# Attention-output evacuation moved from the Vector engine to the Scalar engine, with the per-head tensor-engine schedule re-interleaved

A Trainium2 kernel in raw Bass, reviewed for correctness before it was run.

## The reference

~~~python
import numpy as np
import jax
import jax.numpy as jnp
def _softmax(x, axis=-1):
    return jax.nn.softmax(x, axis=axis)
def _gelu(x):
    return jax.nn.gelu(x, approximate=True)
def _silu(x):
    return jax.nn.silu(x)
def _sigmoid(x):
    return jax.nn.sigmoid(x)
def _layernorm(x, axis=-1, eps=1e-05):
    m = jnp.mean(x, axis=axis, keepdims=True)
    v = jnp.var(x, axis=axis, keepdims=True)
    return (x - m) / jnp.sqrt(v + eps)
def _scatter_add(tgt, idx, src, axis=0):
    return tgt.at[idx].add(src)
def _segment_sum(src, seg, n):
    return jax.ops.segment_sum(src, seg, n)
kernel_name = 'mk_perceiver_d1_seqx_r4_891283'
def setup_inputs(seed: int=0):
    np.random.seed(seed)
    _w = jnp.asarray
    def _rec_inputs():
        import jax
        import jax.numpy as jnp
        _rk = jax.random.key(seed)
        x = -0.0003929 + 0.9999 * jax.random.normal(jax.random.fold_in(_rk, 1), (1, 256, 512), jnp.float32)
        _lenS = 256 - jax.random.randint(jax.random.fold_in(_rk, 7), (1,), 0, max(1, 256 // 4) + 1, jnp.int32)
        _lenS2 = 4096 - jax.random.randint(jax.random.fold_in(_rk, 8), (1,), 0, max(1, 4096 // 4) + 1, jnp.int32)
        _ctx_2048P = jax.random.normal(jax.random.fold_in(_rk, 11), (1, 16, 512), jnp.float32)
        _ctx_2048c = jax.random.dirichlet(jax.random.fold_in(_rk, 511), 0.3 * jnp.ones((16,), jnp.float32), (1, 4096))
        _ctx_2048t = jnp.einsum('bsk,bkd->bsd', _ctx_2048c, _ctx_2048P)
        _ctx_2048t = _ctx_2048t * jax.lax.rsqrt(jnp.mean(jnp.square(_ctx_2048t)) + 1e-12) * 0.953939
        ctx_2048 = -0.000514642 + 1.00011 * (_ctx_2048t + 0.3 * jax.random.normal(jax.random.fold_in(_rk, 611), (1, 4096, 512), jnp.float32))
        return (x, ctx_2048)
    x, ctx_2048 = _rec_inputs()
    def _L0_xattn_setup():
        import jax, jax.numpy as jnp
        import numpy as np
        NUM_HEADS = 16
        def _qdq(x):
            s = jnp.maximum(jnp.max(jnp.abs(x), axis=-1, keepdims=True) / 127.0, 1e-08)
            return jnp.clip(jnp.round(x / s), -127.0, 127.0) * s
        key = jax.random.key(seed)
        ks = jax.random.split(key, 8)
        B, N, M, D = (2, 1024, 128, 512)
        w_std = 0.02
        return {'x': jax.random.normal(ks[0], (B, N, D), jnp.float32), 'cond': jax.random.normal(ks[1], (B, M, D), jnp.float32), 'wq': jax.random.normal(ks[2], (D, D), jnp.float32) * w_std, 'bq': jax.random.normal(ks[3], (D,), jnp.float32) * w_std, 'wkv': jax.random.normal(ks[4], (2 * D, D), jnp.float32) * w_std, 'bkv': jax.random.normal(ks[5], (2 * D,), jnp.float32) * w_std, 'wp': jax.random.normal(ks[6], (D, D), jnp.float32) * w_std, 'bp': jax.random.normal(ks[7], (D,), jnp.float32) * w_std}
    _L0_xattn_all = _L0_xattn_setup()
    _L0_xattn_in = {k: v for k, v in _L0_xattn_all.items() if k in ('wq', 'bq', 'wkv', 'bkv', 'wp', 'bp')}
    del _L0_xattn_all
    def _L0_attn_setup():
        import jax, jax.numpy as jnp
        import numpy as np
        B, S, HID = (1, 1024, 512)
        NH, NKV, D = (16, 4, 128)
        QPG = NH // NKV
        GROUP = (QPG + 2) * D
        TOTAL = NKV * GROUP
        key = jax.random.key(seed)
        k0, k1, k2 = jax.random.split(key, 3)
        x = jax.random.normal(k0, (B, S, HID), dtype=jnp.float32)
        weight_qkv = jax.random.normal(k1, (TOTAL, HID), dtype=jnp.float32) * 0.02
        weight_proj = jax.random.normal(k2, (HID, NH * D), dtype=jnp.float32) * 0.02
        return {'x': x, 'weight_qkv': weight_qkv, 'weight_proj': weight_proj}
    _L0_attn_all = _L0_attn_setup()
    _L0_attn_in = {k: v for k, v in _L0_attn_all.items() if k in ('weight_qkv', 'weight_proj')}
    del _L0_attn_all
    def _L0_ffn_setup():
        import jax, jax.numpy as jnp
        import numpy as np
        HIDDEN = 512
        INTER = 2048
        BATCH, LOCAL_SEQ = (2, 1024)
        key = jax.random.key(seed)
        k1, k2, k3 = jax.random.split(key, 3)
        h_shard = jax.random.normal(k1, (BATCH, LOCAL_SEQ, HIDDEN), dtype=jnp.float32)
        w_gate_up = jax.random.normal(k2, (2 * INTER, HIDDEN), dtype=jnp.float32) * 0.02
        w_down = jax.random.normal(k3, (HIDDEN, INTER), dtype=jnp.float32) * 0.02
        return {'h_shard': h_shard, 'w_gate_up': w_gate_up, 'w_down': w_down}
    _L0_ffn_all = _L0_ffn_setup()
    _L0_ffn_in = {k: v for k, v in _L0_ffn_all.items() if k in ('w_gate_up', 'w_down')}
    del _L0_ffn_all
    return {'x': x, 'ctx_2048': ctx_2048, 'L0_xattn_wq': _L0_xattn_in['wq'], 'L0_xattn_bq': _L0_xattn_in['bq'], 'L0_xattn_wkv': _L0_xattn_in['wkv'], 'L0_xattn_bkv': _L0_xattn_in['bkv'], 'L0_xattn_wp': _L0_xattn_in['wp'], 'L0_xattn_bp': _L0_xattn_in['bp'], 'L0_attn_weight_qkv': _L0_attn_in['weight_qkv'], 'L0_attn_weight_proj': _L0_attn_in['weight_proj'], 'L0_ffn_w_gate_up': _L0_ffn_in['w_gate_up'], 'L0_ffn_w_down': _L0_ffn_in['w_down']}
def reference(x, ctx_2048, L0_xattn_wq, L0_xattn_bq, L0_xattn_wkv, L0_xattn_bkv, L0_xattn_wp, L0_xattn_bp, L0_attn_weight_qkv, L0_attn_weight_proj, L0_ffn_w_gate_up, L0_ffn_w_down):
    import jax
    import jax.numpy as jnp
    def _L0_xattn_ref(x, cond, wq, bq, wkv, bkv, wp, bp):
        import jax, jax.numpy as jnp
        import numpy as np
        NUM_HEADS = 16
        def _qdq(x):
            s = jnp.maximum(jnp.max(jnp.abs(x), axis=-1, keepdims=True) / 127.0, 1e-08)
            return jnp.clip(jnp.round(x / s), -127.0, 127.0) * s
        B, N, C = x.shape
        M = cond.shape[1]
        H = NUM_HEADS
        Dh = C // H
        q = _qdq(x) @ _qdq(wq).T + bq
        kv = cond @ wkv.T + bkv
        k, v = jnp.split(kv, 2, axis=-1)
        q = q.reshape(B, N, H, Dh)
        k = k.reshape(B, M, H, Dh)
        v = v.reshape(B, M, H, Dh)
        scale = 1.0 / np.sqrt(Dh)
        attn = jax.nn.softmax(jnp.einsum('bnhd,bmhd->bhnm', q, k) * scale, axis=-1)
        o = jnp.einsum('bhnm,bmhd->bnhd', attn, v).reshape(B, N, C)
        out = _qdq(o) @ _qdq(wp).T + bp
        return out
    def _L0_attn_ref(x, weight_qkv, weight_proj):
        import jax, jax.numpy as jnp
        import numpy as np
        B, S, HID = (1, 1024, 512)
        NH, NKV, D = (16, 4, 128)
        QPG = NH // NKV
        GROUP = (QPG + 2) * D
        TOTAL = NKV * GROUP
        b, s, _ = x.shape
        qkv = jnp.einsum('bsh,ph->bsp', x, weight_qkv).reshape(b, s, NKV, GROUP)
        q = qkv[..., :QPG * D].reshape(b, s, NKV, QPG, D)
        k = qkv[..., QPG * D:(QPG + 1) * D]
        v = qkv[..., (QPG + 1) * D:]
        scale = 1.0 / jnp.sqrt(jnp.float32(D))
        scores = jnp.einsum('bsgqd,btgd->bgqst', q, k) * scale
        causal = jnp.tril(jnp.ones((s, s), dtype=bool))
        scores = jnp.where(causal, scores, jnp.finfo(scores.dtype).min)
        attn = jax.nn.softmax(scores, axis=-1)
        out = jnp.einsum('bgqst,btgd->bsgqd', attn, v)
        out = out.reshape(b, s, NH * D)
        return jnp.einsum('bse,he->bsh', out, weight_proj)
    def _L0_ffn_ref(h_shard, w_gate_up, w_down):
        import jax, jax.numpy as jnp
        import numpy as np
        HIDDEN = 512
        INTER = 2048
        BATCH, LOCAL_SEQ = (2, 1024)
        batch, local_seq, hidden = h_shard.shape
        gate_up = jnp.einsum('bsh,oh->bso', h_shard, w_gate_up)
        gate, up = jnp.split(gate_up, 2, axis=-1)
        h = jax.nn.silu(gate) * up
        out = jnp.einsum('bsi,hi->bsh', h, w_down)
        return out
    x = x + _L0_xattn_ref(_layernorm(x, axis=-1), ctx_2048, L0_xattn_wq, L0_xattn_bq, L0_xattn_wkv, L0_xattn_bkv, L0_xattn_wp, L0_xattn_bp)
    x = x + _L0_attn_ref(_layernorm(x, axis=-1), L0_attn_weight_qkv, L0_attn_weight_proj)
    x = x + _L0_ffn_ref(_layernorm(x, axis=-1), L0_ffn_w_gate_up, L0_ffn_w_down)
    return x
_drawn_inputs = setup_inputs
def setup_inputs(seed=0):
    import zlib
    import numpy as np
    out = dict(_drawn_inputs(seed))
    spreads = {}
    factors = {'L0_xattn_wq': 7.764, 'L0_xattn_bq': 64.0, 'L0_xattn_bkv': 5.427, 'L0_xattn_bp': 2.67}
    for name, (base, spread) in spreads.items():
        noise = np.random.default_rng([zlib.crc32(name.encode()), seed]).standard_normal(out[name].shape)
        drawn = base * np.exp(spread * noise) if base else spread * noise
        out[name] = jnp.asarray(drawn.astype(out[name].dtype))
    for name, factor in factors.items():
        out[name] = (out[name] * factor).astype(out[name].dtype)
    return out
~~~

## The kernel before

This version passed the check below.

Parts that the change does not touch are left out, as marked.

~~~python
from contextlib import ExitStack
import numpy as np
import concourse.bass as bass
from concourse import mybir
F32 = mybir.dt.float32
F32R = mybir.dt.float32r
BF16 = mybir.dt.bfloat16
ALU = mybir.AluOpType
ACT = mybir.ActivationFunctionType
AX = mybir.AxisListType
P = 128
N = 256
NT = N // P
D = 512
KT = D // P
M = 4096
H = 16
DH = D // H
HPG = P // DH
SPLIT_ROWS = 3 * DH
MAX_ROWS = 2
MT = M // P
CHUNKS = MT // 4
CW = 4 * N
XSCALE = float(DH) ** -0.5
NKV = 4
QPG = 4
HD = 128
SSCALE = float(HD) ** -0.5
MASKED = -3.0e38
MAGIC = 12582912.0
QMAX = 127.0
QMIN_SCALE = 1e-8
EPS = 1e-5
CTX0 = 2
NCTX = M // D
SK = CTX0 + NCTX
SV = SK + 1
SQ0 = SK + 2
FF0 = SQ0 + 2 * NKV
FF_UNITS = 4
NSTREAM = FF0 + 3 * FF_UNITS
# ... lines 43 to 54 left out
def positive(value):
    return not isinstance(value, int) or value > 0
def wait(eng, sem, value):
    if positive(value):
        eng.wait_ge(sem, value)
def perceiver(nc, x_in, stream, wq_in, wp_in, bias_cols, bias_rows, out):
    with ExitStack() as ctx:
        def sem(name):
            return ctx.enter_context(nc.semaphore(name))
        def sb(name, shape, dt, scope=None):
            return (scope or ctx).enter_context(nc.sbuf_tensor(name, shape, dt))
        kh_dram = nc.dram_tensor("kh_scratch", [D, M], F32, kind="Internal").ap()
        kl_dram = nc.dram_tensor("kl_scratch", [D, M], F32, kind="Internal").ap()
        qh_dram = nc.dram_tensor("qh_scratch", [D, N], F32, kind="Internal").ap()
        ql_dram = nc.dram_tensor("ql_scratch", [D, N], F32, kind="Internal").ap()
# ... lines 70 to 101 left out
        with ExitStack() as ab:
# ... lines 103 to 119 left out
            with ExitStack() as b:
                k_stack = [sb(f"k_stack{i}", [P, M], F32R, b) for i in range(2)]
                p_ring = sb("p_ring", [P, 4, CW], F32, b)
                v_head = [sb(f"v_head{i}", [P, MT, DH + 1], F32, b) for i in range(2)]
                q_max = [sb(f"q_max{i}", [P, N], F32R, b) for i in range(2)]
                q_stack = [sb(f"q_stack{i}", [P, N], F32R, b) for i in range(2)]
                o_t = sb("o_t", [P, N], F32, b)
        with ExitStack() as cd:
            f_ring.append(sb("f_ring2", [P, KT, D], F32, cd))
# ... lines 129 to 152 left out
        ps = ctx.enter_context(nc.psum_tensor("ps", [P, 8, 512], F32))
# ... lines 154 to 160 left out
        w_used = sem("w_used")
        consts_ready = sem("consts_ready")
        pool_order, dve_order = sem("pool_order"), sem("dve_order")
        dve_order_b, dve_order_c, dve_order_d = sem("dve_order_b"), sem("dve_order_c"), sem("dve_order_d")
        var_ready, rstd_ready = sem("var_ready"), sem("rstd_ready")
        quant_ready, tr_done, tr_evac = sem("quant_ready"), sem("tr_done"), sem("tr_evac")
        diag_ready, row_done, row_evac = sem("diag_ready"), sem("row_done"), sem("row_evac")
        q_done, qh_ready, ql_ready = sem("q_done"), sem("qh_ready"), sem("ql_ready")
        q_stored = sem("q_stored")
        v_done, v_evac = sem("v_done"), sem("v_evac")
        k_done, kh_evac, kl_evac = sem("k_done"), sem("kh_evac"), sem("kl_evac")
        k_stored = [sem(f"k_stored{g}") for g in range(KT)]
        ks_loaded = [[sem(f"ks_loaded{i}_{q}") for q in range(4)] for i in range(2)]
        qm_loaded = [sem(f"qm_loaded{i}") for i in range(2)]
        qs_loaded = [sem(f"qs_loaded{i}") for i in range(2)]
        ones_set = sem("ones_set")
        max_done, max_read = sem("max_done"), sem("max_read")
        negm_ready, mrow_done, mrow_ready = sem("negm_ready"), sem("mrow_done"), sem("mrow_ready")
        s_done, exp_done, pv_done = sem("s_done"), sem("exp_done"), sem("pv_done")
        vh_ready, ot_evac, merge_done, o_done = sem("vh_ready"), sem("ot_evac"), sem("merge_done"), sem("o_done")
        proj_done, x_added = sem("proj_done"), sem("x_added")
        xhat_ready, xt_done, xth_ready, xtl_ready = sem("xhat_ready"), sem("xt_done"), sem("xth_ready"), sem("xtl_ready")
        mask_ready = sem("mask_ready")
        lin_done, linh_ready, linl_ready = sem("lin_done"), sem("linh_ready"), sem("linl_ready")
        sc_done, sc_read, bias_ready = sem("sc_done"), sem("sc_read"), sem("bias_ready")
        pe_ready, pn_ready = sem("pe_ready"), sem("pn_ready")
        pt_done, pth_ready, ptl_ready = sem("pt_done"), sem("pth_ready"), sem("ptl_ready")
        vg_ready, av_done, oth_ready, otl_ready = sem("vg_ready"), sem("av_done"), sem("oth_ready"), sem("otl_ready")
        pp_done, pp_added = sem("pp_done"), sem("pp_added")
        gu_done, gate_ready, hid_ready = sem("gu_done"), sem("gate_ready"), sem("hid_ready")
        hth_ready, htl_ready = sem("hth_ready"), sem("htl_ready")
# ... lines 192 to 199 left out
        def parts(s, which):
            if isinstance(s, int) and s < CTX0:
                return wkv_h[s], wkv_l[s]
            return h_ring[which], l_ring[which]
        def high(act, s, which, loads):
            act.wait_ge(f_loaded[which], 16 * loads)
            nc.scalar.copy(parts(s, which)[0][:], f_ring[which][:]).then_inc(h_ready, 1)
        def low(dve, s, which):
            h, l = parts(s, which)
# ... lines 209 to 211 left out
        def three_pass(out_ap, lh, ll, rh, rl, start, stop):
            nc.tensor.matmul(out_ap, lh, rh, start=start, stop=False)
            nc.tensor.matmul(out_ap, lh, rl, start=False, stop=False)
            return nc.tensor.matmul(out_ap, ll, rh, start=False, stop=stop)
        def layer_norm(dve, order, nth):
            for t in range(NT):
# ... lines 218 to 224 left out
            return nc.vector.tensor_scalar(x_hat[:, 1, :], x_cur[:, 1, :], mean_var[:, 1, 0:1],
                                           rstd[:, 1:2], ALU.subtract, ALU.mult)
        def quantize(order, values, biggest, scale, inverse, tiles):
            order.step(nc.vector.tensor_reduce(biggest, values, axis=AX.X, op=ALU.max,
                                               apply_absolute_value=True))
            order.step(nc.vector.tensor_scalar(scale, biggest, 1.0 / QMAX, QMIN_SCALE, ALU.mult, ALU.max))
# ... lines 231 to 234 left out
            order.step(nc.vector.tensor_scalar(values, values, MAGIC, QMAX, ALU.subtract, ALU.min))
        def quantize_tokens(order, values):
            quantize(order, values[:], amax[:], tok_s[:], tok_inv[:], NT)
            nc.vector.tensor_scalar_max(tok_q[:], values[:], -QMAX).then_inc(quant_ready, 1)
        def transpose_tokens():
            to = bank(4).bitcast(BF16).rearrange("p (k n) -> p k n", k=KT)
# ... lines 241 to 246 left out
        def _(sp):
# ... lines 248 to 251 left out
            for half in range(2):
                sp.wait_ge(w_used, half + 1)
                sp.dma_start((o_all, w_raw)[half][:], wp_in.rearrange("(o p) i -> p o i", p=P)[
                    :, 2 * half:2 * half + 2, :]).then_inc(w_loaded[half], 16)
            def store_q():
                for g in range(KT):
# ... lines 258 to 282 left out
            def load_q(to, done, h):
                for r, src in enumerate((qh_dram, qh_dram, ql_dram)):
                    sp.dma_start(to[r * DH:(r + 1) * DH, :].bitcast(F32), src[bass.ts(h, DH), :]).then_inc(done, 16)
            def load_k(p, h, quarter):
                at = slice(quarter * M // 4, (quarter + 1) * M // 4)
                for r, src in enumerate((kh_dram, kl_dram, kh_dram)):
                    sp.dma_start(k_stack[p][r * DH:(r + 1) * DH, at].bitcast(F32),
                                 src[bass.ts(h, DH), at]).then_inc(ks_loaded[p][quarter], 16)
            for h in range(2):
                load_q(q_max[h], qm_loaded[h], h)
# ... lines 293 to 326 left out
            sp.wait_ge(out_stored, 16 * NT)
        @block.gpsimd
        def _(pool):
            order = Order(pool, pool_order)
            order.step(nc.gpsimd.memset(minus_half[:], -0.5))
            for tile in (ident, ident_b, pick):
                order.step(nc.gpsimd.memset(tile[:], 0.0))
            nc.gpsimd.memset(ones[:], 1.0).then_inc(consts_ready, 1)
            for tile in (ident, ident_b):
                nc.gpsimd.affine_select(out=tile[:], in_=tile[:], compare_op=ALU.not_equal, fill=1.0, base=0,
                                        pattern=[[-1, P]], channel_multiplier=1).then_inc(consts_ready, 1)
            for first in (0, 64):
                order.step(nc.gpsimd.affine_select(out=pick[:], in_=pick[:], compare_op=ALU.not_equal, fill=1.0,
                                                   base=-first, pattern=[[-1, DH + 1]], channel_multiplier=1))
            pool.wait_ge(var_ready, 1)
            nc.gpsimd.tensor_tensor(rstd[:], var_eps[:], minus_half[:], ALU.pow).then_inc(rstd_ready, 1)
            pool.wait_ge(ks_loaded[0][0], 48)
            nc.gpsimd.memset(o_t[:], 0.0).then_inc(ones_set, 1)
            for i in range(2):
                pool.wait_ge(ones_set, 2 * i + 1)
                nc.gpsimd.memset(v_head[i][:, :, DH:DH + 1], 1.0).then_inc(ones_set, 1)
                pool.wait_ge(ones_set, 2 * i + 2)
                nc.gpsimd.memset(k_stack[i][SPLIT_ROWS:P, :].bitcast(F32), 1.0).then_inc(ones_set, 1)
            pool.wait_ge(ones_set, 5)
            def copy_v(h, p):
                wait(pool, pv_done, 8 * h - 8)
                nc.gpsimd.tensor_copy(v_head[p][:, :, 0:DH], v_all[:, h, :, :]).then_inc(vh_ready, 1)
            for h in range(2):
                copy_v(h, h)
            with pool.Fori(1, H // 2) as i:
                copy_v(2 * i, 0)
                copy_v(2 * i + 1, 1)
            pool.wait_ge(o_done, NT * H)
            order.step(nc.gpsimd.memset(mask[:], 0.0))
            nc.gpsimd.affine_select(out=mask[:], in_=mask[:], compare_op=ALU.is_ge, fill=MASKED, base=0,
                                    pattern=[[P, NT], [-1, N]], channel_multiplier=1).then_inc(mask_ready, 1)
            pool.wait_ge(var_ready, 2)
            nc.gpsimd.tensor_tensor(rstd[:], var_eps[:], minus_half[:], ALU.pow).then_inc(rstd_ready, 1)
            pool.wait_ge(linl_ready, 4)
            def copy_group(g):
                wait(pool, av_done, 4 * g)
                nc.gpsimd.tensor_copy(vg_h[:], vs_h[:, :, bass.ts(g, HD)].bitcast(F32)).then_inc(vg_ready, 1)
                nc.gpsimd.tensor_copy(vg_l[:], vs_l[:, :, bass.ts(g, HD)].bitcast(F32)).then_inc(vg_ready, 1)
            copy_group(0)
            with pool.Fori(1, NKV) as g:
                copy_group(g)
            pool.wait_ge(var_ready, 3)
            nc.gpsimd.tensor_tensor(rstd[:], var_eps[:], minus_half[:], ALU.pow).then_inc(rstd_ready, 1)
        @block.scalar
        def _(act):
            act.dma_start(x_cur[:], x_in.rearrange("(t p) d -> p t d", p=P)).then_inc(x_loaded, 16)
            for half in range(2):
                act.dma_start((o_all, w_raw)[half][:], wq_in.rearrange("(o p) i -> p o i", p=P)[
                    :, 2 * half:2 * half + 2, :]).then_inc(w_loaded[half], 16)
            act.dma_start(biases[:], bias_cols).then_inc(rows_loaded, 16)
            act.dma_start(bv_row[:], bias_rows[:, 0:D]).then_inc(rows_loaded, 16)
# ... lines 383 to 385 left out
            def evacuate_transposed(count, banks, to):
                act.wait_ge(tr_done, count)
                for i, b in enumerate(banks):
                    per = KT // len(banks)
                    nc.scalar.copy(to[:, per * i:per * (i + 1), :].rearrange("p k n -> p (k n)"),
                                   bank(b).bitcast(BF16)).then_inc(tr_evac, 1)
            def context_chunk(i, k):
                c = 2 * i + k
                wait(act, k_done, 4 * c)
                high(act, c + 3, 1 - k, i + 2 + k)
                for mt in range(4):
                    act.wait_ge(v_done, 4 * c + mt + 1)
                    nc.scalar.copy(v_all[:, :, 4 * c + mt, :],
                                   bank(2 + mt % 2).rearrange("p (h d) -> p h d", d=DH)).then_inc(v_evac, 1)
                if isinstance(i, int) and c == 0:
                    evacuate_transposed(1, (4,), tok_t)
                    evacuate_transposed(2, (5, 6), wq_t)
                    act.wait_ge(rows_loaded, 48)
                if isinstance(i, int) and c == 1:
                    evacuate_transposed(3, (7, 4), wp_t)
                    act.wait_ge(row_done, 1)
                    nc.scalar.copy(swp_row[:], bank(5)).then_inc(row_evac, 1)
                    act.wait_ge(row_done, 2)
                    nc.scalar.copy(sx_row[:], bank(6)[:, 0:N]).then_inc(row_evac, 1)
                for g in range(KT):
                    act.wait_ge(k_done, 4 * c + g + 1)
                    wait(act, k_stored[g], 32 * c)
                    nc.scalar.activation(kh_buf[:, g, :], bank(g % 2), ACT.Identity,
                                         bias=biases[:, KT + g:KT + g + 1]).then_inc(kh_evac, 1)
            context_chunk(0, 0)
            context_chunk(0, 1)
            with act.Fori(1, NCTX // 2) as i:
                context_chunk(i, 0)
                context_chunk(i, 1)
            act.wait_ge(k_done, KT * NCTX)
            high(act, SV, 1, uses(SV))
            def exponentials(h):
                for c in range(CHUNKS):
                    act.wait_ge(s_done, 8 * h + c + 1)
                    wait(act, pv_done, 8 * h + c - 3)
                    nc.scalar.activation(p_ring[:, c % 4, :], ps[:, 2 * (c % 2):2 * (c % 2) + 2, :].rearrange(
                        "p b n -> p (b n)"), ACT.Exp, scale=XSCALE).then_inc(exp_done, 1)
            exponentials(0)
            with act.Fori(1, H) as h:
                exponentials(h)
            evacuate_transposed(4, (4,), tok_t)
            def normalized_high(nth):
                for u in range(2):
                    act.wait_ge(xt_done, 2 * nth + u + 1)
                    nc.scalar.copy(xt_h[:, 2 * u:2 * u + 2, :].rearrange("p k n -> p (k n)"),
                                   bank(6 + u)).then_inc(xth_ready, 1)
            def flat(ap):
                return ap.rearrange("p a n -> p (a n)")
            normalized_high(0)
            for u in range(2):
                act.wait_ge(lin_done, 1 + u)
                nc.scalar.copy(flat(kt_h[:, 2 * u:2 * u + 2, :]), bank(4 + u)).then_inc(linh_ready, 1)
            high(act, SQ0, 0, uses(SQ0))
            for t in range(NT):
                act.wait_ge(lin_done, 3 + t)
                nc.scalar.copy(vs_h[:, t, :], bank(4 + t)).then_inc(linh_ready, 1)
            high(act, SQ0 + 1, 1, uses(SQ0 + 1))
            for u in range(2):
                act.wait_ge(lin_done, 5 + u)
                nc.scalar.copy(flat(qt_h[:, 2 * u:2 * u + 2, :]), bank(4 + u)).then_inc(linh_ready, 1)
            def group(g, more):
                def exponential(j):
# ... lines 453 to 457 left out
                def transposed_high(j):
                    act.wait_ge(pt_done, 4 * g + j + 1)
                    if j > 0:
                        act.wait_ge(av_done, 4 * g + j)
                    nc.scalar.copy(flat(pt_h[:]), bank(2)).then_inc(pth_ready, 1)
                def output_high(j):
                    act.wait_ge(av_done, 4 * g + j + 1)
                    nc.scalar.copy(ot_h[:, j, :], bank(3)[:, 0:N]).then_inc(oth_ready, 1)
                def next_query(u):
                    act.wait_ge(lin_done, 2 * g + 7 + u)
                    act.wait_ge(sc_done, 4 * g + 2 * u + 2)
                    nc.scalar.copy(flat(qt_h[:, 2 * u:2 * u + 2, :]), bank(4 + u)).then_inc(linh_ready, 1)
                exponential(0)
                exponential(1)
# ... lines 472 to 499 left out
            def unit(u, more):
                for v in range(2):
                    act.wait_ge(gu_done, 4 * u + 2 * v + 1)
                    nc.scalar.activation(gate[:, v, :], bank(v), ACT.Silu).then_inc(gate_ready, 1)
                    act.wait_ge(hid_ready, 2 * u + v + 1)
                    nc.scalar.copy(flat(ht_h[:, 2 * v:2 * v + 2, :]), hid[:, v, :]).then_inc(hth_ready, 1)
                    if more:
                        act.wait_ge(gu_done, 4 * u + 2 * v + 2)
# ... lines 508 to 515 left out
        def _(dve):
# ... lines 517 to 525 left out
            def quantize_weight_half(nth, scales):
                half = nth % 2
                raw = (o_all, w_raw)[half]
                dve.wait_ge(w_loaded[half], 16 * (nth // 2 + 1))
                quantize(order, raw[:], w_amax[:, 0:2], scales[:, 2 * half:2 * half + 2], w_inv[:, 0:2], 2)
                if nth == 2:
                    dve.wait_ge(tr_done, 2)
                nc.vector.tensor_scalar_max(w_q[:, 2 * half:2 * half + 2, :], raw[:], -QMAX).then_inc(w_used, 1)
                dve.wait_ge(w_used, nth + 1)
            def weight_and_token_rows():
# ... lines 536 to 543 left out
            def split_queries():
                dve.wait_ge(row_evac, 2)
                for g in range(KT):
                    dve.wait_ge(q_done, g // 2 + 1)
                    at = slice((g % 2) * N, (g % 2 + 1) * N)
                    order.step(nc.vector.scalar_tensor_tensor(
                        out=q_f[:], in0=bank(7 if g < 2 else 4)[:, at], scalar=wq_s[:, g:g + 1], in1=sx_row[:],
                        op0=ALU.mult, op1=ALU.mult))
                    nc.vector.tensor_scalar(qh_buf[:, g, :].bitcast(F32R), q_f[:], biases[:, g:g + 1], None,
                                            ALU.add).then_inc(qh_ready, 1)
                    dve.wait_ge(qh_ready, g + 1)
# ... lines 555 to 558 left out
            def context_chunk(i, k):
                c = 2 * i + k
                low(dve, c + 3, 1 - k)
                if isinstance(i, int) and c == 1:
                    for nth in (2, 3):
                        quantize_weight_half(nth, wp_s)
# ... lines 565 to 579 left out
            order = Order(dve, dve_order_b)
            def chunk_maxima(h, first, last):
                for j in range(first, last):
                    dve.wait_ge(max_done, 16 * h + j + 1)
                    nc.vector.reduce_max(m_part[:, j // NT, j % NT:j % NT + 1], bank(4 + j % 2),
                                         AX.X).then_inc(max_read, 1)
            def minus_maximum(h, p):
                dve.wait_ge(max_read, 16 * h + 16)
                order.step(nc.vector.tensor_reduce(neg_m[:], m_part[:].rearrange("p c t -> p t c"), axis=AX.X,
                                                   op=ALU.max, negate=True))
                order.step(nc.vector.tensor_copy(neg_hl[:, :, 0].bitcast(F32R), neg_m[:]))
                nc.vector.tensor_tensor(neg_hl[:, :, 1], neg_m[:], neg_hl[:, :, 0],
                                        ALU.subtract).then_inc(negm_ready, 1)
                dve.wait_ge(mrow_done, h + 1)
                nc.vector.tensor_copy(q_stack[p][SPLIT_ROWS:SPLIT_ROWS + MAX_ROWS, :],
                                      bank(7)[SPLIT_ROWS:SPLIT_ROWS + MAX_ROWS, 0:N]).then_inc(mrow_ready, 1)
            def evacuate_output(h):
                dve.wait_ge(pv_done, 8 * h + 8)
                for at in (0, 64):
                    nc.vector.tensor_copy(o_t[at:at + DH + 1, :], bank(6)[at:at + DH + 1, 0:N]).then_inc(ot_evac, 1)
            def normalize_output(h):
                dve.wait_ge(merge_done, h + 1)
                order.step(nc.vector.reciprocal(r_den[:], bank(7).rearrange("p (t c) -> p t c", c=64)[:, 0:NT, DH]))
                for t in range(NT):
                    nc.vector.tensor_scalar(o_all[:, t, bass.ts(h, DH)], bank(7)[:, 64 * t:64 * t + DH],
                                            r_den[:, t:t + 1], None, ALU.mult).then_inc(o_done, 1)
            chunk_maxima(0, 0, 16)
            minus_maximum(0, 0)
            low(dve, SV, 1)
            dve.wait_ge(ones_set, 5)
            chunk_maxima(1, 0, 16)
            minus_maximum(1, 1)
            def head(h, p):
                evacuate_output(h - 1)
                chunk_maxima(h + 1, 0, 9)
                normalize_output(h - 1)
                chunk_maxima(h + 1, 9, 16)
                minus_maximum(h + 1, 1 - p)
            with dve.Fori(0, H // 2 - 1) as i:
                order.enter(4, i, 6)
                head(2 * i + 1, 1)
                head(2 * i + 2, 0)
                order.leave(4, H // 2 - 1)
            for h in (H - 2, H - 1):
                evacuate_output(h)
                normalize_output(h)
            dve.wait_ge(o_done, NT * H)
            for t in range(NT):
                order.step(nc.vector.tensor_tensor(o_all[:, t, :], o_all[:, t, :], bv_row[:], ALU.add))
            quantize_tokens(order, o_all)
            for t in range(NT):
                dve.wait_ge(proj_done, t + 1)
                order.step(nc.vector.scalar_tensor_tensor(out=x_hat[:, t, :], in0=bank(t), scalar=tok_s[:, t:t + 1],
                                                          in1=swp_row[:], op0=ALU.mult, op1=ALU.mult))
                order.step(nc.vector.tensor_tensor(x_cur[:, t, :], x_cur[:, t, :], x_hat[:, t, :], ALU.add))
            layer_norm(dve, order, 2).then_inc(xhat_ready, 1)
            def flat(ap):
                return ap.rearrange("p a n -> p (a n)")
            def low_of(to, whole, high_part, done):
                nc.vector.tensor_tensor(to, whole, high_part.bitcast(F32), ALU.subtract).then_inc(done, 1)
# ... lines 640 to 658 left out
            def group(g, more):
                def mask_and_maximum(j):
# ... lines 661 to 666 left out
                    order.step(nc.vector.tensor_reduce(s_max[:, j % 2, :], probs[:, j % 2], axis=AX.X, op=ALU.max,
                                                       negate=True))
                    nc.vector.tensor_scalar_mul(s_bias[:, j % 2, :], s_max[:, j % 2, :], SSCALE).then_inc(bias_ready, 1)
                def normalize(j):
                    dve.wait_ge(pe_ready, 8 * g + 2 * j + 2)
                    order.step(nc.vector.reciprocal(s_inv[:, j % 2, :], s_sum[:, j % 2, :]))
                    for st in range(NT):
                        ins = nc.vector.tensor_scalar(probs[:, j % 2, st, :], probs[:, j % 2, st, :],
                                                      s_inv[:, j % 2, st:st + 1], None, ALU.mult)
                        ins.then_inc(pn_ready, 1)
                def transposed_low(j):
# ... lines 678 to 745 left out
        def _(pe):
            def at128(t):
                return slice(t * P, (t + 1) * P)
            def split_chunk(s):
# ... lines 750 to 764 left out
            def project_queries():
# ... lines 766 to 769 left out
                nc.tensor.matmul(bank(5), ones[:], diag[:].rearrange("p a n -> p (a n)"), start=True,
                                 stop=True).then_inc(row_done, 1)
                pe.wait_ge(diag_ready, KT + NT)
                nc.tensor.matmul(bank(6)[:, 0:N], ones[:], diag[:, 0:NT, :].rearrange("p a n -> p (a n)"),
                                 start=True, stop=True).then_inc(row_done, 1)
                pe.wait_ge(tr_evac, 5)
                for g in range(KT):
                    to = bank(7 if g < 2 else 4)[:, (g % 2) * N:(g % 2 + 1) * N]
                    for kt in range(KT):
                        last = nc.tensor.matmul(to, wq_t[:, kt, at128(g)], tok_t[:, kt, :], start=kt == 0,
                                                stop=kt == KT - 1)
                    if g % 2 == 1:
                        last.then_inc(q_done, 1)
            def context_chunk(i, k):
                c = 2 * i + k
                split_chunk(c + CTX0)
                for mt in range(4):
                    wait(pe, v_evac, 4 * c + mt - 1)
                    for kt in range(KT):
                        last = three_pass(bank(2 + mt % 2), h_ring[k][:, kt, at128(mt)], l_ring[k][:, kt, at128(mt)],
                                          wkv_h[1][:, kt, :], wkv_l[1][:, kt, :], kt == 0, kt == KT - 1)
                    last.then_inc(v_done, 1)
                if isinstance(i, int) and c == 0:
                    prepare_queries()
                if isinstance(i, int) and c == 1:
                    project_queries()
                for g in range(KT):
                    wait(pe, kl_evac, 4 * c + g - 1)
                    for kt in range(KT):
                        last = three_pass(bank(g % 2), wkv_h[0][:, kt, at128(g)], wkv_l[0][:, kt, at128(g)],
                                          h_ring[k][:, kt, :], l_ring[k][:, kt, :], kt == 0, kt == KT - 1)
                    last.then_inc(k_done, 1)
            context_chunk(0, 0)
            context_chunk(0, 1)
            with nc.tensor.Fori(1, NCTX // 2) as i:
                context_chunk(i, 0)
                context_chunk(i, 1)
            def maximum_pass(h, p, loads, first, last):
                for j in range(first, last):
                    mc, t = j // NT, j % NT
                    if j == 0:
                        pe.wait_ge(qm_loaded[p], 48 * loads)
                    if j % 4 == 0:
                        pe.wait_ge(ks_loaded[p][j // 4], 48 * loads)
                    wait(pe, max_read, 16 * h + j - 1)
                    nc.tensor.matmul(bank(4 + j % 2), q_max[p][0:SPLIT_ROWS, at128(t)],
                                     k_stack[p][0:SPLIT_ROWS, mc * D:(mc + 1) * D], start=True,
                                     stop=True).then_inc(max_done, 1)
            def maximum_rows(h):
                pe.wait_ge(negm_ready, h + 1)
                wait(pe, o_done, NT * h - NT)
                for t in range(NT):
                    last = nc.tensor.matmul(bank(7)[SPLIT_ROWS:SPLIT_ROWS + MAX_ROWS, at128(t)], neg_hl[:, t, :],
                                            ident[:], start=True, stop=True)
                last.then_inc(mrow_done, 1)
            def merge(h):
                pe.wait_ge(ot_evac, 2 * h + 2)
                for t in range(NT):
                    last = nc.tensor.matmul(bank(7)[:, 64 * t:64 * t + DH + 1], o_t[0:64 + DH + 1, at128(t)],
                                            pick[0:64 + DH + 1, :], start=True, stop=True)
                last.then_inc(merge_done, 1)
            def scores(h, p, loads, c):
                if c == 0:
                    pe.wait_ge(mrow_ready, h + 1)
                    pe.wait_ge(qs_loaded[p], 48 * loads)
                wait(pe, exp_done, 8 * h + c - 1)
                for k in range(4):
                    last = nc.tensor.matmul(ps[:, 2 * (c % 2) + k // 2, (k % 2) * N:(k % 2 + 1) * N],
                                            k_stack[p][0:SPLIT_ROWS + MAX_ROWS, at128(4 * c + k)],
                                            q_stack[p][0:SPLIT_ROWS + MAX_ROWS, :], start=True, stop=True)
                last.then_inc(s_done, 1)
            def values(h, p, c):
                pe.wait_ge(exp_done, 8 * h + c + 1)
                if c == 0:
                    pe.wait_ge(vh_ready, h + 1)
                    wait(pe, ot_evac, 2 * h)
                for k in range(4):
                    t = 4 * c + k
                    last = nc.tensor.matmul(bank(6)[64 * (k % 2):64 * (k % 2) + DH + 1, 0:N], v_head[p][:, t, :],
                                            p_ring[:, c % 4, k * N:(k + 1) * N], start=t < 2, stop=t >= MT - 2)
                last.then_inc(pv_done, 1)
            MAX_AT = (0, 3, 6, 9, 12, 14, 16, 16, 16)
            def head(h, p, loads, next_loads, merges=True):
                for c in range(CHUNKS):
                    scores(h, p, loads, c)
                    if merges and c == 2:
                        merge(h - 1)
                    if next_loads is not None:
                        maximum_pass(h + 1, 1 - p, next_loads, MAX_AT[c], MAX_AT[c + 1])
                        if c == CHUNKS - 1:
                            maximum_rows(h + 1)
                    if c > 0:
                        values(h, p, c - 1)
                values(h, p, CHUNKS - 1)
            maximum_pass(0, 0, 1, 0, 16)
            maximum_rows(0)
            pe.wait_ge(ones_set, 5)
            head(0, 0, 1, 1, merges=False)
            with nc.tensor.Fori(0, H // 2 - 1) as i:
                head(2 * i + 1, 1, i + 1, i + 2)
                head(2 * i + 2, 0, i + 2, i + 2)
            head(H - 1, 1, H // 2, None)
            merge(H - 1)
            pe.wait_ge(quant_ready, 2)
            transpose_tokens().then_inc(tr_done, 1)
            pe.wait_ge(tr_evac, 6)
            for t in range(NT):
                for kt in range(KT):
                    last = nc.tensor.matmul(bank(t), tok_t[:, kt, at128(t)], wp_t[:, kt, :], start=kt == 0,
                                            stop=kt == KT - 1)
                last.then_inc(proj_done, 1)
            def transpose_normalized(nth):
                pe.wait_ge(xhat_ready, nth + 1)
                for kt in range(KT):
                    for t in range(NT):
                        last = nc.tensor.transpose(
                            bank(6 + kt // 2)[:, (kt % 2) * N + t * P:(kt % 2) * N + (t + 1) * P],
                            x_hat[:, t, at128(kt)], ident[:])
                    if kt % 2 == 1:
                        last.then_inc(xt_done, 1)
                pe.wait_ge(xtl_ready, 2 * nth + 2)
            def project_to_columns(w, u, to):
                for v in range(2):
                    for kt in range(KT):
                        last = three_pass(to[:, v * N:(v + 1) * N], h_ring[w][:, kt, at128(2 * u + v)],
                                          l_ring[w][:, kt, at128(2 * u + v)], xt_h[:, kt, :], xt_l[:, kt, :],
                                          kt == 0, kt == KT - 1)
                return last
# ... lines 898 to 902 left out
            for t in range(NT):
                pe.wait_ge(linl_ready, t + 1)
                for kt in range(KT):
                    last = three_pass(bank(4 + t), xt_h[:, kt, at128(t)], xt_l[:, kt, at128(t)],
                                      h_ring[1][:, kt, :], l_ring[1][:, kt, :], kt == 0, kt == KT - 1)
                last.then_inc(lin_done, 1)
# ... lines 909 to 912 left out
            def group(g, more):
                def scores(j):
# ... lines 915 to 917 left out
                    for st in range(NT):
                        last = three_pass(bank(j % 2)[:, st * N:(st + 1) * N], qt_h[:, j, at128(st)],
                                          qt_l[:, j, at128(st)], kt_h[:, g, :], kt_l[:, g, :], True, True)
                    last.then_inc(sc_done, 1)
                def next_query(u):
# ... lines 923 to 926 left out
                def transpose_probs(j):
# ... lines 928 to 934 left out
                    last.then_inc(pt_done, 1)
                def values(j):
                    pe.wait_ge(ptl_ready, 4 * g + j + 1)
                    if j > 0:
# ... lines 939 to 973 left out
            def unit(u):
# ... lines 975 to 979 left out
                for half in range(2):
                    pe.wait_ge(htl_ready, 2 * u + half + 1)
                    for t in range(NT):
                        for kt in (2 * half, 2 * half + 1):
# ... lines 984 to 989 left out
def kernel(**inputs):
# ... lines 991 to 1001 left out
    projections = [packed(proj_t[g * D:(g + 1) * D]) for g in range(NKV)]
    def of_groups(first):
        return packed(np.concatenate([qkv[g * group_rows + first:g * group_rows + first + HD]
                                      for g in range(NKV)]).T)
# ... lines 1006 to 1017 left out
    arrays = {
# ... lines 1019 to 1023 left out
        "bias_rows": np.tile(np.concatenate([bkv[D:], array("L0_xattn_bp")]), (P, 1)),
# ... lines 1025 to 1027 left out
    args = [nc.dram_tensor(name, a.shape, mybir.dt.from_np(a.dtype), kind="ExternalInput").ap()
            for name, a in arrays.items()]
    out = nc.dram_tensor("out", (N, D), F32, kind="ExternalOutput").ap()
# ... lines 1031 to 1034 left out
~~~

## The change

The change takes the per-head copy of the attention output out of PSUM off the busy Vector engine and gives it to the Scalar engine as one 97-row copy. The unused rows between the two halves are zeroed once in PSUM, so `o_t` no longer needs its own memset. On the tensor engine, the last value chunk of each head is deferred into the next head's first chunk. The maximum-pass tiles are spread between half-chunks of value matmuls, so that TensorE waits less on the exponentials and on the maxima reads.

~~~diff
--- before.py
+++ after.py
@@ -17,8 +17,9 @@
 H = 16
 DH = D // H
 HPG = P // DH
 SPLIT_ROWS = 3 * DH
+OT_ROWS = 64 + DH + 1
 MAX_ROWS = 2
 MT = M // P
 CHUNKS = MT // 4
 CW = 4 * N
@@ -172,9 +173,9 @@
         k_stored = [sem(f"k_stored{g}") for g in range(KT)]
         ks_loaded = [[sem(f"ks_loaded{i}_{q}") for q in range(4)] for i in range(2)]
         qm_loaded = [sem(f"qm_loaded{i}") for i in range(2)]
         qs_loaded = [sem(f"qs_loaded{i}") for i in range(2)]
-        ones_set = sem("ones_set")
+        ones_set, gap_zeroed = sem("ones_set"), sem("gap_zeroed")
         max_done, max_read = sem("max_done"), sem("max_read")
         negm_ready, mrow_done, mrow_ready = sem("negm_ready"), sem("mrow_done"), sem("mrow_ready")
         s_done, exp_done, pv_done = sem("s_done"), sem("exp_done"), sem("pv_done")
         vh_ready, ot_evac, merge_done, o_done = sem("vh_ready"), sem("ot_evac"), sem("merge_done"), sem("o_done")
@@ -340,15 +341,13 @@
                                                    base=-first, pattern=[[-1, DH + 1]], channel_multiplier=1))
             pool.wait_ge(var_ready, 1)
             nc.gpsimd.tensor_tensor(rstd[:], var_eps[:], minus_half[:], ALU.pow).then_inc(rstd_ready, 1)
             pool.wait_ge(ks_loaded[0][0], 48)
-            nc.gpsimd.memset(o_t[:], 0.0).then_inc(ones_set, 1)
             for i in range(2):
+                nc.gpsimd.memset(v_head[i][:, :, DH:DH + 1], 1.0).then_inc(ones_set, 1)
                 pool.wait_ge(ones_set, 2 * i + 1)
-                nc.gpsimd.memset(v_head[i][:, :, DH:DH + 1], 1.0).then_inc(ones_set, 1)
+                nc.gpsimd.memset(k_stack[i][SPLIT_ROWS:P, :].bitcast(F32), 1.0).then_inc(ones_set, 1)
                 pool.wait_ge(ones_set, 2 * i + 2)
-                nc.gpsimd.memset(k_stack[i][SPLIT_ROWS:P, :].bitcast(F32), 1.0).then_inc(ones_set, 1)
-            pool.wait_ge(ones_set, 5)
             def copy_v(h, p):
                 wait(pool, pv_done, 8 * h - 8)
                 nc.gpsimd.tensor_copy(v_head[p][:, :, 0:DH], v_all[:, h, :, :]).then_inc(vh_ready, 1)
             for h in range(2):
@@ -418,17 +417,23 @@
                 context_chunk(i, 0)
                 context_chunk(i, 1)
             act.wait_ge(k_done, KT * NCTX)
             high(act, SV, 1, uses(SV))
-            def exponentials(h):
+            def evacuate_output(h):
+                act.wait_ge(pv_done, 8 * h + 8)
+                nc.scalar.copy(o_t[0:OT_ROWS, :], bank(6)[0:OT_ROWS, 0:N]).then_inc(ot_evac, 1)
+            def exponentials(h, first=False):
                 for c in range(CHUNKS):
+                    if c == 1 and not first:
+                        evacuate_output(h - 1)
                     act.wait_ge(s_done, 8 * h + c + 1)
                     wait(act, pv_done, 8 * h + c - 3)
                     nc.scalar.activation(p_ring[:, c % 4, :], ps[:, 2 * (c % 2):2 * (c % 2) + 2, :].rearrange(
                         "p b n -> p (b n)"), ACT.Exp, scale=XSCALE).then_inc(exp_done, 1)
-            exponentials(0)
+            exponentials(0, first=True)
             with act.Fori(1, H) as h:
                 exponentials(h)
+            evacuate_output(H - 1)
             evacuate_transposed(4, (4,), tok_t)
             def normalized_high(nth):
                 for u in range(2):
                     act.wait_ge(xt_done, 2 * nth + u + 1)
@@ -592,37 +597,32 @@
                                         ALU.subtract).then_inc(negm_ready, 1)
                 dve.wait_ge(mrow_done, h + 1)
                 nc.vector.tensor_copy(q_stack[p][SPLIT_ROWS:SPLIT_ROWS + MAX_ROWS, :],
                                       bank(7)[SPLIT_ROWS:SPLIT_ROWS + MAX_ROWS, 0:N]).then_inc(mrow_ready, 1)
-            def evacuate_output(h):
-                dve.wait_ge(pv_done, 8 * h + 8)
-                for at in (0, 64):
-                    nc.vector.tensor_copy(o_t[at:at + DH + 1, :], bank(6)[at:at + DH + 1, 0:N]).then_inc(ot_evac, 1)
             def normalize_output(h):
                 dve.wait_ge(merge_done, h + 1)
                 order.step(nc.vector.reciprocal(r_den[:], bank(7).rearrange("p (t c) -> p t c", c=64)[:, 0:NT, DH]))
                 for t in range(NT):
                     nc.vector.tensor_scalar(o_all[:, t, bass.ts(h, DH)], bank(7)[:, 64 * t:64 * t + DH],
                                             r_den[:, t:t + 1], None, ALU.mult).then_inc(o_done, 1)
+            nc.vector.memset(bank(6)[0:OT_ROWS, 0:N], 0.0).then_inc(gap_zeroed, 1)
             chunk_maxima(0, 0, 16)
             minus_maximum(0, 0)
             low(dve, SV, 1)
-            dve.wait_ge(ones_set, 5)
+            dve.wait_ge(ones_set, 4)
             chunk_maxima(1, 0, 16)
             minus_maximum(1, 1)
             def head(h, p):
-                evacuate_output(h - 1)
-                chunk_maxima(h + 1, 0, 9)
+                chunk_maxima(h + 1, 0, 7)
                 normalize_output(h - 1)
-                chunk_maxima(h + 1, 9, 16)
+                chunk_maxima(h + 1, 7, 16)
                 minus_maximum(h + 1, 1 - p)
             with dve.Fori(0, H // 2 - 1) as i:
                 order.enter(4, i, 6)
                 head(2 * i + 1, 1)
                 head(2 * i + 2, 0)
                 order.leave(4, H // 2 - 1)
             for h in (H - 2, H - 1):
-                evacuate_output(h)
                 normalize_output(h)
             dve.wait_ge(o_done, NT * H)
             for t in range(NT):
                 order.step(nc.vector.tensor_tensor(o_all[:, t, :], o_all[:, t, :], bv_row[:], ALU.add))
@@ -822,12 +822,12 @@
                     last = nc.tensor.matmul(bank(7)[SPLIT_ROWS:SPLIT_ROWS + MAX_ROWS, at128(t)], neg_hl[:, t, :],
                                             ident[:], start=True, stop=True)
                 last.then_inc(mrow_done, 1)
             def merge(h):
-                pe.wait_ge(ot_evac, 2 * h + 2)
+                pe.wait_ge(ot_evac, h + 1)
                 for t in range(NT):
-                    last = nc.tensor.matmul(bank(7)[:, 64 * t:64 * t + DH + 1], o_t[0:64 + DH + 1, at128(t)],
-                                            pick[0:64 + DH + 1, :], start=True, stop=True)
+                    last = nc.tensor.matmul(bank(7)[:, 64 * t:64 * t + DH + 1], o_t[0:OT_ROWS, at128(t)],
+                                            pick[0:OT_ROWS, :], start=True, stop=True)
                 last.then_inc(merge_done, 1)
             def scores(h, p, loads, c):
                 if c == 0:
                     pe.wait_ge(mrow_ready, h + 1)
@@ -837,39 +837,53 @@
                     last = nc.tensor.matmul(ps[:, 2 * (c % 2) + k // 2, (k % 2) * N:(k % 2 + 1) * N],
                                             k_stack[p][0:SPLIT_ROWS + MAX_ROWS, at128(4 * c + k)],
                                             q_stack[p][0:SPLIT_ROWS + MAX_ROWS, :], start=True, stop=True)
                 last.then_inc(s_done, 1)
-            def values(h, p, c):
-                pe.wait_ge(exp_done, 8 * h + c + 1)
-                if c == 0:
-                    pe.wait_ge(vh_ready, h + 1)
-                    wait(pe, ot_evac, 2 * h)
-                for k in range(4):
+            def values(h, p, c, half):
+                if half == 0:
+                    pe.wait_ge(exp_done, 8 * h + c + 1)
+                    if c == 0:
+                        pe.wait_ge(vh_ready, h + 1)
+                        wait(pe, ot_evac, h)
+                for k in (2 * half, 2 * half + 1):
                     t = 4 * c + k
                     last = nc.tensor.matmul(bank(6)[64 * (k % 2):64 * (k % 2) + DH + 1, 0:N], v_head[p][:, t, :],
                                             p_ring[:, c % 4, k * N:(k + 1) * N], start=t < 2, stop=t >= MT - 2)
-                last.then_inc(pv_done, 1)
-            MAX_AT = (0, 3, 6, 9, 12, 14, 16, 16, 16)
-            def head(h, p, loads, next_loads, merges=True):
+                if half == 1:
+                    last.then_inc(pv_done, 1)
+            MAX_TILES = (2, 3, 3, 3, 3, 2, 0, 0)
+            def head(h, p, loads, next_loads, first=False):
+                j = 0
+                def maxima(upto):
+                    nonlocal j
+                    if next_loads is not None and upto > j:
+                        maximum_pass(h + 1, 1 - p, next_loads, j, upto)
+                        j = upto
                 for c in range(CHUNKS):
                     scores(h, p, loads, c)
-                    if merges and c == 2:
+                    before = sum(MAX_TILES[:c])
+                    maxima(before + min(1, MAX_TILES[c]))
+                    if c == 2 and not first:
                         merge(h - 1)
-                    if next_loads is not None:
-                        maximum_pass(h + 1, 1 - p, next_loads, MAX_AT[c], MAX_AT[c + 1])
-                        if c == CHUNKS - 1:
-                            maximum_rows(h + 1)
-                    if c > 0:
-                        values(h, p, c - 1)
-                values(h, p, CHUNKS - 1)
+                    if c == CHUNKS - 1 and next_loads is not None:
+                        maximum_rows(h + 1)
+                    for half in range(2):
+                        if c > 0:
+                            values(h, p, c - 1, half)
+                        elif not first:
+                            values(h - 1, 1 - p, CHUNKS - 1, half)
+                        maxima(before + min(2 + half, MAX_TILES[c]))
             maximum_pass(0, 0, 1, 0, 16)
             maximum_rows(0)
-            pe.wait_ge(ones_set, 5)
-            head(0, 0, 1, 1, merges=False)
+            pe.wait_ge(ones_set, 4)
+            pe.wait_ge(gap_zeroed, 1)
+            head(0, 0, 1, 1, first=True)
             with nc.tensor.Fori(0, H // 2 - 1) as i:
                 head(2 * i + 1, 1, i + 1, i + 2)
                 head(2 * i + 2, 0, i + 2, i + 2)
             head(H - 1, 1, H // 2, None)
+            for half in range(2):
+                values(H - 1, 1, CHUNKS - 1, half)
             merge(H - 1)
             pe.wait_ge(quant_ready, 2)
             transpose_tokens().then_inc(tr_done, 1)
             pe.wait_ge(tr_evac, 6)
~~~

## The check

The check is the build for the chip, then a run in the instruction-level simulator with its race detector on. The run must end, and the outputs must be finite and agree with the reference within bounds. The ways it can end:

A. it passes
B. a data race: two accesses to the same memory (SBUF, PSUM or DRAM) that nothing orders, a PSUM bank conflict among them
C. a semaphore race: a wait that different increments can meet, or an increment or clear that is not ordered with a wait and can change what the wait sees
D. deadlock or hang: instructions wait on each other for ever, whether the build finds the cycle, the simulator stops, or the run times out
E. NaN or inf turns up in an output or on the way
F. wrong values: finite, but they differ from the reference by more than the check allows
G. a read of memory that was never written or still holds another tile's data, or an access out of bounds
H. the build refuses the kernel: no space, an operand or instruction that the hardware rules do not allow, or a check of the builder such as low-precision accumulation
I. the chip stops the program with an error

## The review, before the run

**Bank 6, zeroing and accumulation.** The DVE `memset(bank(6)[0:OT_ROWS, 0:N], 0.0)` follows the last earlier use of the bank. That use is the ACT copy into `sx_row`, and DVE has waited on it with `dve.wait_ge(row_evac, 2)`. PE waits on `gap_zeroed` before head 0. Value matmuls write rows 0–32 and 64–96. A start matmul clears written-bits, not data (the Trainium skill, PSUM page), so rows 33–63 stay zero. Starts fall at t = 0, 1 and stops at t = 30, 31, as before. Safe.

**Bank 6, evacuation.** ACT waits `pv_done >= 8*h + 8`, copies, and increments `ot_evac` once. `values(h, p, 0, 0)` waits `ot_evac >= h`, which is the copy of head h-1. Safe.

**`o_t`.** ACT overwrites it for head h-1 after `pv_done` 8h. PE issues that increment after `merge(h-2)`, so the old read is finished. Safe.

**`ones_set`.** There are four increments, the Pool waits are 1, 2, 3, 4, and the PE and DVE waits are 4. The visible code has no remaining wait on 5.

**Deferred values.** At c = 0 of head h, PE runs chunk 7 of head h-1 from `v_head[1 - p]` and ring slot 3. The wait is `exp_done` 8h, met by the previous `exponentials`. ACT's wait for `pv_done` 8h comes after its own chunk-0 exponential, so there is no cycle. `copy_v` still waits for `8*h - 8`, the completed count of head h-2.

**Maximum tiles.** `MAX_TILES` sums to 16. Before `merge(h-1)`, PE has issued 2 + 3 + 1 = 6 tiles. DVE wants 7 before `normalize_output(h-1)`. Tile 6 comes just after the merge and needs only five reads. Tile 8 needs seven reads, all made before the normalize. No deadlock. `order.enter(4, i, 6)` still matches two heads of three steps.

**Bank 7 inside the loop.** `merge(h-1)` overwrites columns 0–32 and 64–96, which `normalize_output(h-2)` read. The order comes from `maximum_rows(h)` in the previous head: `wait(pe, o_done, NT * h - NT)` covers heads 0 to h-2. The row maxima in bank 7 are covered by `mrow_ready`. Safe wherever `maximum_rows` runs.

**Bank 7 at the tail (least trusted).** The last head is called with `next_loads=None`, so there is no `maximum_rows(16)`. The last `o_done` wait on PE is `maximum_rows(15)`, with value 2·15 − 2 = 28, which covers heads 0–13. `merge(14)` at c = 2 of head 15 is therefore safe.

After head 15, PE runs `merge(15)`, whose only wait is `pe.wait_ge(ot_evac, h + 1)`, that is 16. It writes the columns of bank 7 that DVE reads in `normalize_output(14)`: the reciprocal and two `tensor_scalar` ops.

In the old code DVE raised `ot_evac`, and `evacuate_output(15)` followed `normalize_output(14)` in DVE program order. The wait for 32 therefore also ordered the bank-7 reads. Now ACT raises it, and ACT waits only on `pv_done` and `s_done`, both from PE.

Between `merge(14)` and `merge(15)`, PE waits only on `exp_done`, also from ACT. The `vh_ready` and `mrow_ready` waits come earlier and say nothing of `normalize_output(14)`. No path leads from DVE's reads to PE's write; a wait for `o_done >= 30` is missing.

In time, DVE probably finishes several chunks earlier, so values would likely be right. The accesses are still unordered on the same bank and bytes, which is what a race detector reports.

**Layouts and numerics.** The ACT copy is fp32 PSUM to fp32 SBUF from partition 0, the DVE PSUM write is 4-byte, and the arithmetic is unchanged.

Chances: A 11%, B 81%, C 2%, D 3%, E 0.5%, F 1%, G 1%, H 0.5%, I 0%.

Forecast: B

## The result

The version failed with a data race.

~~~text
PsumBankConflict: PSUM bank conflict (core 0): PE WRITE(ps) and the earlier DVE READ(ps) both use PSUM bank 7, partitions 0-31, and nothing orders them: the earlier instruction is DVE instruction #472 and engine PE is only synchronized with DVE instructions through #469. Two engines may not access one 2048-byte PSUM bank within the same 32-partition quadrant at the same time, reads included and whether or not their bytes overlap (here partitions 0-127 on DVE and 0-127 on PE): the bank is one single-ported RAM per partition and the hardware does not arbitrate. On trn2 the NEFF runs to completion and NRT reports TRAINIUM_NC_ERROR_TYPE_PSUM_COLLISION (NRT_EXEC_COMPLETED_WITH_ERR, code 1004), a colliding read can return corrupted data and a colliding Activation or DVE write is mostly dropped; measured for every pairing of a PE write, an Activation read or write and a DVE read or write in one block, clean across quadrants and across banks. Order the two with a semaphore wait, or put them on different banks. (neuron-cc's scheduler fences such pairs, in a pass concourse does not run; Tile serializes the accesses to each PSUM bank.)
Prior Instruction I-1637 : DVE TensorScalarPtr out=[dt.float32@o_all_set+960:[[1024, 128], [1, 32]]] in=[dt.float32@ps_set+3648:[[4096, 128], [1, 32]], dt.float32@r_den_set+1:[[2, 128], [1, 1]]] op0=AluOpType.mult reverse0=False op1=AluOpType.bypass reverse1=False apply_transpose=False is_tensor_scalar_addr=False is_scalar_tensor_tensor=False is_tensor_tensor_scan=False negate_second_output=False  update:S[o_done]++1
Current Instruction I-3149 :  PE Matmult wait:S[ot_evac]>=16 out=[dt.float32@ps_set+3584:[[4096, 128], [1, 33]]] in=[dt.float32@pick_set:[[33, 97], [1, 33]], dt.float32@o_t_set:[[256, 97], [1, 128]]] start_tensor_calc=True stop_tensor_calc=True tile_size=(128, 128) tile_position=(0, 0) 
~~~

## The repair

A later version passed the same check. Against the failing version:

~~~diff
--- before.py
+++ after.py
@@ -877,18 +877,19 @@
             pe.wait_ge(ones_set, 4)
             pe.wait_ge(gap_zeroed, 1)
             head(0, 0, 1, 1, first=True)
             with nc.tensor.Fori(0, H // 2 - 1) as i:
                 head(2 * i + 1, 1, i + 1, i + 2)
                 head(2 * i + 2, 0, i + 2, i + 2)
             head(H - 1, 1, H // 2, None)
             for half in range(2):
                 values(H - 1, 1, CHUNKS - 1, half)
+            pe.wait_ge(o_done, NT * (H - 1))
             merge(H - 1)
             pe.wait_ge(quant_ready, 2)
             transpose_tokens().then_inc(tr_done, 1)
             pe.wait_ge(tr_evac, 6)
             for t in range(NT):
                 for kt in range(KT):
                     last = nc.tensor.matmul(bank(t), tok_t[:, kt, at128(t)], wp_t[:, kt, :], start=kt == 0,
                                             stop=kt == KT - 1)
                 last.then_inc(proj_done, 1)
~~~

## Why

The fault is at the end of the per-head loop, where PE reuses PSUM bank 7 for `merge(15)` and no wait covers the DVE reads made for head 14.

**Naming the two instructions.** Bank 7 starts at fp32 offset 7·512 = 3584 in `ps`.

- The prior instruction reads `ps_set+3648`, which is column 64 of bank 7, with `r_den_set+1`. So it has t = 1.
- It writes `o_all_set+960`. Since 960 = 512 + 14·32, this is t = 1, h = 14: the second `tensor_scalar` of `normalize_output(14)`.
- The current instruction writes 33 columns from `ps_set+3584` and waits `S[ot_evac]>=16`. With `pe.wait_ge(ot_evac, h + 1)`, this is the first matmul of `merge(15)`.

**What orders PE after DVE.** For a head inside the loop, `maximum_rows(h)` runs in the preceding head and has `wait(pe, o_done, NT * h - NT)`. That covers `normalize_output` of heads 0 to h-2 before `merge(h-1)` overwrites bank 7.

The last head is called as `head(H - 1, 1, H // 2, None)`, so there is no `maximum_rows(16)`. The last such wait is in `maximum_rows(15)`, with value 2·15 − 2 = 28, which covers heads 0–13. The scores of head 15 also wait `mrow_ready` for 16, which covers DVE through `minus_maximum(15)`. DVE runs `normalize_output(14)` after that, and PE takes no later wait on a DVE semaphore before `merge(15)`.

The message says PE is synchronized with DVE through #469 and that the read is #472. This fits a last known instruction at the end of `minus_maximum(15)`, followed by a reciprocal and two `tensor_scalar` ops. The bodies of `Order` and `order.leave` are not printed, so that count is only consistent, not proved.

**Why the change exposed it.** Before, DVE raised `ot_evac`. In the tail loop `evacuate_output(15)` came after `normalize_output(14)` in DVE's program, so `merge(15)` waiting for 32 was also behind the bank-7 reads. After the change ACT raises `ot_evac`, and `evacuate_output(15)` on ACT waits only on `pv_done`, which PE itself raises. The wait still protects `o_t` but says nothing about `normalize_output(14)`.

**The repair.** It adds one line, `pe.wait_ge(o_done, NT * (H - 1))`, directly before `merge(H - 1)`. The value is 30. DVE raises `o_done` twice per head in head order, so 30 is reached only when the second `tensor_scalar` of head 14 has completed. That is the prior instruction in the message, and both earlier reads are behind it too.

This is a cure, since the write cannot start before the reads are done. It cannot deadlock: `normalize_output(14)` needs `merge_done` at 15, which `merge(14)` gives at c = 2 of head 15, earlier in PE's code. The other lines of the hunk are context. The version with this single addition passed, so the PSUM memset, the deferred value chunk and the `MAX_TILES` schedule needed no repair.

**Not settled.** The evidence does not show whether the failing version's values would have been right, nor how far apart in time the read and the write were.

## On a chip

The Trainium skill's PSUM page says that a TensorE write and a VectorE read in one bank and quadrant at the same time raise an error and that the read can return wrong data, so a true overlap would do harm. By the code, DVE has only three small instructions to run after `merge(14)`, while PE still has five score chunks and seven value chunks of head 15 to go, so in ordinary timing they would probably not meet. No chip run is shown; the ordering rests on luck rather than on a wait.

## The review in hindsight

The forecast was right, and the deciding step was to treat the tail as its own case: "The last head is called with `next_loads=None`, so there is no `maximum_rows(16)`." Counting the last `o_done` wait as 28 and asking which engine now raises `ot_evac` showed that no path led from `normalize_output(14)` to `merge(15)`. The review also named the missing wait with its value, `o_done >= 30`, which is what the repair adds.

One phrase is loose. "The same bank and bytes" holds for `merge(15)` and the three DVE reads taken together, but not for the pair that the tool printed. That read covers columns 64–95 and that matmul writes columns 0–32 of bank 7, so the report rests on the shared bank and quadrants alone.

## What to carry to other kernels

When an instruction that raises a semaphore moves to another engine, list everything that the old engine had done before it in program order. Every waiter on that semaphore loses that cover unless another wait supplies it. Check the first and last trips apart from the loop body, because a wait that sits in an optional step, such as work for the next head, may be absent there. In PSUM, order the accesses of two different engines by bank and quadrant, reads included, even where the columns differ.
